# A change to a kernel

A Trainium2 kernel in raw Bass. Each change is traced through the code before it is run; then its result is given, and at the end why.

## The inputs

From the reference program:

~~~python
kernel_name = 'mk_conv_seq_d1_conv_nchw256_4bc06a'
_drawn_inputs = setup_inputs
def setup_inputs(seed: int = 0):
    np.random.seed(seed)
    _w = jnp.asarray
    def _rec_inputs():
        import jax
        import jax.numpy as jnp
        _gk = jax.random.key(seed)
        x = 7.22e-05 + 1 * jax.random.normal(jax.random.fold_in(_gk, 1), (32, 256, 32, 32), jnp.float32)
        return x
    x = _rec_inputs()
    def _L0_conv_setup():
        import jax, jax.numpy as jnp
        import numpy as np
        T_FRAME = 8
        BN_EPS = 1e-05
        def _conv1x1(x_flat, w, b):
            return jnp.einsum('oc,ncp->nop', w, x_flat) + b[None, :, None]
        key = jax.random.key(seed)
        ks = jax.random.split(key, 9)
        N, C, H, W = (32, 256, 32, 32)
        scale = 1.0 / np.sqrt(C)
        return {'x': jax.random.normal(ks[0], (N, C, H, W), dtype=jnp.float32), 'w1': jax.random.normal(ks[1], (C, C), dtype=jnp.float32) * scale, 'b1': jax.random.normal(ks[2], (C,), dtype=jnp.float32) * 0.01, 'w2': jax.random.normal(ks[3], (C, C), dtype=jnp.float32) * scale, 'b2': jax.random.normal(ks[4], (C,), dtype=jnp.float32) * 0.01, 'w0': jax.random.normal(ks[5], (C, C), dtype=jnp.float32) * scale, 'b0': jax.random.normal(ks[6], (C,), dtype=jnp.float32) * 0.01, 'gamma': jax.random.normal(ks[7], (C,), dtype=jnp.float32) * 0.1 + 1.0, 'beta': jax.random.normal(ks[8], (C,), dtype=jnp.float32) * 0.01}
    _L0_conv_all = _L0_conv_setup()
    _L0_conv_in = {k: v for k, v in _L0_conv_all.items() if k in ('w1', 'b1', 'w2', 'b2', 'w0', 'b0', 'gamma', 'beta', )}
    del _L0_conv_all
    return {
        "x": x,
        "L0_conv_w1": _L0_conv_in["w1"],
        "L0_conv_b1": _L0_conv_in["b1"],
        "L0_conv_w2": _L0_conv_in["w2"],
        "L0_conv_b2": _L0_conv_in["b2"],
        "L0_conv_w0": _L0_conv_in["w0"],
        "L0_conv_b0": _L0_conv_in["b0"],
        "L0_conv_gamma": _L0_conv_in["gamma"],
        "L0_conv_beta": _L0_conv_in["beta"],
    }
def setup_inputs(seed=0):
    import zlib
    import numpy as np
    out = dict(_drawn_inputs(seed))
    spreads = {}
    factors = {'L0_conv_b1': 8.0, 'L0_conv_b2': 8.0, 'L0_conv_b0': 8.0, 'L0_conv_beta': 8.0}
    for name, (base, spread) in spreads.items():
        noise = np.random.default_rng([zlib.crc32(name.encode()), seed]).standard_normal(out[name].shape)
        drawn = base * np.exp(spread * noise) if base else spread * noise
        out[name] = jnp.asarray(drawn.astype(out[name].dtype))
    for name, factor in factors.items():
        out[name] = (out[name] * factor).astype(out[name].dtype)
    return out
~~~

## The kernel

This version passes the check below. Parts that the changes do not touch are left out, as marked.

~~~python
from contextlib import ExitStack
import numpy as np
import concourse.bass as bass
from concourse import mybir
from concourse.alu_op_type import AluOpType as ALU
ACT = mybir.ActivationFunctionType
F32 = mybir.dt.float32
F32R = mybir.dt.float32r
AX_X = mybir.AxisListType.X
P = 128
T = 8
SBUF_START = 16640
EPS = 1e-5
# ... lines 14 to 49 stand in the diff
    step, eighth = divmod(k - LAG, STRIPS)
    return step, eighth // 4, eighth % 4 // 2, eighth % 2 == 1
def out_tiles(k):
    step, half, m, _ = out_quarter(k)
    if step == 0:
        return [(f, 4 * half + 2 * m + f) for f in range(2)]
    if step > 0:
        return [(step + 1, 4 * (step + 1) + 2 * half + m)]
    return [(T - 1, 4 * (T - 1) + 2 * half + m - N_OUT)]
def conv_attention_norm(nc, x, w1, b1, w2, b2, w0, b0, gamma, beta, out):
    N, C, H, W = x.shape
    HW = H * W
    VIDEOS = N // T
    assert C == 2 * P and HW == STRIPS * P and N % T == 0
    SCALE = float(C) ** -0.5
    CW = C + 2
    HALF = HW // 2
    x_d = x.rearrange("n (c p) h w -> n p c (h w)", p=P)
    out_d = out.rearrange("n (c p) h w -> n p c (h w)", p=P)
    attended_d = nc.dram_tensor("attended", (N, P, 2, HW), F32, kind="Internal").ap()
    with ExitStack() as ctx:
        def sem(name):
            return ctx.enter_context(nc.semaphore(name))
        places = {}
        top = [SBUF_START]
        def sb(name, shape, dt, at=None):
            size = int(np.prod(shape[1:])) * 4
            places[name] = top[0] if at is None else at
            if at is None:
                top[0] += -(-size // 32) * 32
            return nc.alloc_sbuf_tensor_at(name, shape, dt, offset=places[name])
        def psum(name, shape):
            return ctx.enter_context(nc.psum_tensor(name, shape, F32))
        stats = sb("stats", [P, 2, 2 * N, 6], F32)
        gamma_c = sb("gamma_c", [P, 2], F32)
        beta_c = sb("beta_c", [P, 2], F32)
        weights_loaded = sem("weights_loaded")
        ident_zero = sem("ident_zero")
        ident_ready = sem("ident_ready")
        prep_mm = sem("prep_mm")
        prep_hi = sem("prep_hi")
        prep_ready = sem("prep_ready")
        x_loaded = sem("x_loaded")
        x_hi = sem("x_hi")
        x_split = sem("x_split")
        scores_done = sem("scores_done")
        max_done = sem("max_done")
        shift_done = sem("shift_done")
# ... lines 98 to 111 stand in the diff
        out_copied = sem("out_copied")
        stats_done = sem("stats_done")
        out_stored = [sem(f"out_stored{i}") for i in range(STAGES)]
# ... lines 115 to 130 stand in the diff
        ident = sb("ident", [P, P], F32)
        r_all = sb("r_all", [P, T, STRIPS], F32)
        negmax = sb("negmax", [P, 2], F32)
        shift = sb("shift", [P, 2], F32)
        total = sb("total", [P, 2], F32)
        inverse = sb("inverse", [P, 2], F32)
        xh, xl = xs[:, :, 0], xs[:, :, 1]
# ... lines 138 to 148 stand in the diff
        pairs = [sb(f"pair{i}", [P, 2, 2, HW], F32, at=places[name] + k * FRAME) for i, (name, k) in enumerate(homes)]
        moments = sb("moments", [P, 2, 2], F32)
        varied = sb("varied", [P, 2], F32)
        root = sb("root", [P, 2], F32)
        guess = sb("guess", [P, 2], F32)
        error = sb("error", [P, 2], F32)
        gain = sb("gain", [P, 2], F32)
        offset = sb("offset", [P, 2], F32)
        chain = sem("chain")
        var_ready = sem("var_ready")
        root_ready = sem("root_ready")
        affine_ready = sem("affine_ready")
        pair_loaded = [sem(f"pair_loaded{i}") for i in range(RING)]
# ... lines 162 to 170 stand in the diff
            @block.gpsimd
            def _(pool):
                nc.gpsimd.memset(ident[:], 0.0).then_inc(ident_zero, 1)
# ... lines 174 to 200 stand in the diff
                            n = v * T + (frame if tile >= 0 else frame - T)
                            sp_.wait_ge(out_copied, nth(v, N_OUT, tile))
                            sp_.dma_start(attended_d[n][:, m, half * HALF:(half + 1) * HALF],
                                          stage[:, tile % STAGES, :]).then_inc(out_stored[tile % STAGES], 16)
                for k in range(HEAD):
                    slot(0, k, first=True)
                with sp_.Fori(0, VIDEOS - 1) as v:
                    for k in range(HEAD, SLOTS):
                        slot(v, k)
                    for k in range(HEAD):
# ... lines 211 to 222 stand in the diff
                        slot(end, k, last=True)
                    else:
                        slot(VIDEOS, k - SLOTS, tail=True)
# ... lines 226 to 233 stand in the diff
                with sp_.Fori(1, ROUNDS) as g:
                    for i in range(RING):
                        sp_.wait_ge(pair_stored[i], 16 * g)
                        load_pair(g * RING + i, i)
            @block.tensor
            def _(pe):
                def product(outs, weights, movings, start=True, stop=True):
                    n = len(weights)
                    for c, (w_hi, w_lo) in enumerate(weights):
                        for w, part in ((w_hi, 0), (w_hi, 1), (w_lo, 0)):
                            for h, o in enumerate(outs):
                                mm = nc.tensor.matmul(o, w, movings[c][h][part],
# ... lines 246 to 252 stand in the diff
                        nc.tensor.matmul(sp[0][:, i, 0:C], w1_s[:, o, span(i, i + 1)], w2_s[:, o, :],
                                         start=o == 0, stop=o == 1)
                for i in range(2):
                    for o in range(2):
                        nc.tensor.transpose(sp[1][:, i, span(o, o + 1)], w0_s[:, o, span(i, i + 1)], ident[:])
                for at, (w, b) in enumerate(((w2_s, b1_c), (w1_s, b2_c))):
                    for m in range(2):
                        for o in range(2):
                            nc.tensor.matmul(op[0][:, 2 * at + m:2 * at + m + 1], w[:, o, span(m, m + 1)],
                                             b[:, o:o + 1], start=o == 0, stop=o == 1)
                for o in range(2):
# ... lines 264 to 285 stand in the diff
                    halves = [slice(h * HALF, (h + 1) * HALF) for h in range(2)]
                    product([sp[BUFFER["scores", k]][:, h, :] for h in range(2)],
                            [(zh[:, c, a], zl[:, c, a]) for c in range(2)],
                            [[(xh[:, key, c, s], xl[:, key, c, s]) for s in halves] for c in range(2)]
                            ).then_inc(scores_done, 1)
                def make_z(v, frame):
# ... lines 292 to 301 stand in the diff
                                [(mh[:, c, span(m, m + 1)], ml[:, c, span(m, m + 1)]) for c in range(2)],
                                [[(xh[:, q, c, s], xl[:, q, c, s]) for s in halves] for c in range(2)]
                                ).then_inc(z_done, 1)
                def make_values(v, frame):
# ... lines 306 to 317 stand in the diff
                            mm = product([sp[BUFFER["values", index]][:, i, 0:CW]],
# ... lines 319 to 331 stand in the diff
                        if not second:
                            if m == 0:
                                pe.wait_ge(turned_split, nth(v, N_STRIP, STRIPS * step + 4 * half + 3))
                                pe.wait_ge(values_split, nth(v, N_VAL, 4 * (step + 1) + 3 if step >= 0 else -1))
# ... lines 336 to 363 stand in the diff
                    for k in range(HEAD, SLOTS):
                        slot(v, k)
                    for k in range(HEAD):
# ... lines 367 to 391 stand in the diff
                        act.wait_ge(z_done, nth(v, N_Z, index + m))
# ... lines 393 to 403 stand in the diff
                            if not (isinstance(v, int) and nth(v, N_OUT, tile - STAGES) <= 0):
# ... lines 405 to 439 stand in the diff
                    for k in range(HEAD, SLOTS):
                        slot(v, k)
                    for k in range(HEAD):
# ... lines 443 to 450 stand in the diff
                act.wait_ge(affine_ready, 1)
                def scale(n, i, g):
                    act.wait_ge(pair_loaded[i], 32 * (g + 1))
                    for c in range(2):
                        nc.scalar.activation(pairs[i][:, 0, c, :], pairs[i][:, 0, c, :], ACT.Identity,
                                             bias=offset[:, c:c + 1], scale=gain[:, c:c + 1]).then_inc(pair_scaled, 1)
# ... lines 457 to 463 left out
                with act.Fori(1, ROUNDS) as g:
                    for i in range(RING):
                        store(g * RING + i - 1, (i - 1) % RING)
                        scale(g * RING + i, i, g)
                store(N - 1, RING - 1)
                for i in range(RING):
                    act.wait_ge(pair_stored[i], 16 * ROUNDS)
            @block.vector
# ... lines 472 to 483 stand in the diff
                for j in range(2):
                    nc.vector.scalar_tensor_tensor(out=wvl[:, j, C:C + 1], in0=op[0][:, 2 + j:3 + j], scalar=SCALE,
                                                   in1=wvh[:, j, C:C + 1].bitcast(F32), op0=ALU.mult, op1=ALU.subtract)
                nc.vector.scalar_tensor_tensor(out=ml[:], in0=sp[0][:, :, 0:C], scalar=SCALE, in1=mh[:].bitcast(F32),
                                               op0=ALU.mult, op1=ALU.subtract)
                nc.vector.tensor_tensor(wvl[:, :, 0:C], sp[1][:, :, 0:C], wvh[:, :, 0:C].bitcast(F32),
                                        ALU.subtract).then_inc(prep_ready, 1)
# ... lines 491 to 517 stand in the diff
                        nc.vector.scalar_tensor_tensor(
# ... lines 519 to 529 stand in the diff
                        for frame, tile in out_tiles(k):
                            n = (v * T + (frame if tile >= 0 else frame - T)) * 2 + half
                            dve.wait_ge(out_copied, nth(v, N_OUT, tile))
                            nc.vector.bn_stats(stats[:, m, n, :], stage[:, tile % STAGES, :]).then_inc(stats_done, 1)
                def slot(v, k, first=False, last=False):
                    step, strip = divmod(k, STRIPS)
                    two = slice(k % 2, k % 2 + 1)
                    r = r_all[:, step, strip:strip + 1]
# ... lines 538 to 569 stand in the diff
                    for k in range(HEAD, SLOTS):
                        slot(v, k)
                    for k in range(HEAD):
# ... lines 573 to 579 stand in the diff
                def link(ins):
                    links[0] += 1
                    ins.then_inc(chain, 1)
                    dve.wait_ge(chain, links[0])
                dve.wait_ge(stats_done, VIDEOS * N_OUT)
                for c in range(2):
                    link(nc.vector.bn_aggr(moments[:, c, :], stats[:, c, :, :].rearrange("p n s -> p (n s)")))
                nc.vector.tensor_scalar(varied[:], moments[:, :, 1], EPS, None, ALU.add).then_inc(var_ready, 1)
                dve.wait_ge(root_ready, 1)
                link(nc.vector.reciprocal(guess[:], root[:]))
                for _ in range(2):
                    link(nc.vector.tensor_tensor(error[:], guess[:], guess[:], ALU.mult))
                    link(nc.vector.tensor_tensor(error[:], error[:], varied[:], ALU.mult))
                    link(nc.vector.tensor_scalar(error[:], error[:], -0.5, 1.5, ALU.mult, ALU.add))
                    link(nc.vector.tensor_tensor(guess[:], guess[:], error[:], ALU.mult))
                link(nc.vector.tensor_tensor(gain[:], guess[:], gamma_c[:], ALU.mult))
                link(nc.vector.tensor_tensor(error[:], gain[:], moments[:, :, 0], ALU.mult))
                nc.vector.tensor_tensor(offset[:], beta_c[:], error[:], ALU.subtract).then_inc(affine_ready, 1)
                with dve.Fori(0, ROUNDS) as g:
                    for i in range(RING):
                        for c in range(2):
                            dve.wait_ge(pair_scaled, 2 * (g * RING + i) + c + 1)
                            nc.vector.tensor_tensor(pairs[i][:, 0, c, :], pairs[i][:, 0, c, :], pairs[i][:, 1, c, :],
                                                    ALU.add).then_inc(pair_summed, 1)
# ... lines 604 to 620 left out
~~~

## The check

Each version is built for the chip and then run in the instruction-level simulator with its race detector on. The run must end, and the outputs must be finite and agree with the reference within bounds. A version can fail by a data race, a semaphore race, a deadlock, NaN or inf, wrong values, a read of memory that it has not written, or a refusal by the build. The simulator fills memory that was never written with NaN and refuses most reads of bytes that still belong to an earlier tile.

## Change 1, to the kernel above

~~~diff
--- before.py
+++ after.py
@@ -14,36 +14,44 @@
 STEPS = T - 1
 STRIPS = 8
 SLOTS = STEPS * STRIPS
-LAG = 5
-HEAD = 9
+BLOCK = 32
+CARRY = 4
+LAG = 8
+HEAD = 12
 XRING = 3
-STAGES = 4
+STAGES = 2
 N_STRIP = SLOTS
+N_PAIR = SLOTS // 4
 N_Z = 2 * STEPS
 N_VAL = 4 * T
 N_SPLIT = 2 * T
 N_OUT = 4 * T
+CARRIED = 16 * 16
 def nth(v, per_video, index):
     return v * per_video + (index + 1)
+def values_frame(k, last=False):
+    step, strip = divmod(k, STRIPS)
+    if k == SLOTS - 1:
+        return None if last else T
+    return step + 1 if strip == (STRIPS - 1 if step < 2 else 4) else None
+def nth_by_two(v, per_video, index):
+    assert per_video % 2 == 0 and index % 2 == 1
+    return (v * (per_video // 2) + (index + 1) // 2) * 2
 def units_of_slot(k):
     units = [("scores", k)]
     step, strip = divmod(k, STRIPS)
     if strip == STRIPS - 1:
         units += [("z", 2 * (step + 1) + m) for m in range(2)]
-    if strip == 4:
-        units += [("values", 4 * (step + 1) + j) for j in range(4)]
-    if k == SLOTS - 2:
-        units += [("values", N_VAL + j) for j in range(4)]
+    frame = values_frame(k)
+    if frame is not None:
+        units += [("values", 4 * frame + j) for j in range(4)]
     return units
+BUFFERS = 3
 UNITS = [u for k in range(SLOTS) for u in units_of_slot(k)]
-assert len(UNITS) % 2 == 0
-BUFFER = {u: n % 2 for n, u in enumerate(UNITS)}
-BUFFER |= {("values", j): BUFFER["values", N_VAL + j] for j in range(4)}
-BUFFER |= {("z", m): BUFFER["z", N_Z + m] for m in range(2)}
-def before_in_buffer(unit, last):
-    n = UNITS.index(unit) - 2
-    while last and UNITS[n][0] == "values" and UNITS[n][1] >= N_VAL:
-        n -= 2
+assert len(UNITS) % BUFFERS == 0
+BUFFER = {u: n % BUFFERS for n, u in enumerate(UNITS)}
+def before_in_buffer(unit):
+    n = UNITS.index(unit) - BUFFERS
     kind, index = UNITS[n]
     return (kind, index) if n >= 0 else (kind, index - {"scores": N_STRIP, "z": N_Z, "values": N_VAL}[kind])
 def out_quarter(k):
@@ -98,14 +106,14 @@
         exp_done = sem("exp_done")
         recip_done = sem("recip_done")
         probs_done = sem("probs_done")
-        turned = sem("turned")
+        flipped = sem("flipped")
+        carried = [sem(f"carried{i}") for i in range(2)]
         turned_hi = sem("turned_hi")
         turned_split = sem("turned_split")
         z_done = sem("z_done")
         z_hi = sem("z_hi")
         z_split = sem("z_split")
         values_done = sem("values_done")
-        values_added = sem("values_added")
         values_hi = sem("values_hi")
         values_split = sem("values_split")
         out_done = sem("out_done")
@@ -115,16 +123,17 @@
         xs = sb("xs", [P, XRING, 2, 2, HW], F32R)
         zs = sb("zs", [P, 2, 2, HW], F32R)
         vs = sb("vs", [P, 2, 2, STRIPS, C], F32R)
-        ps = sb("ps", [P, 2, 2, STRIPS, HALF], F32R)
-        probs = sb("probs", [P, 2, HW], F32)
-        raw = sb("raw", [P, 2, HW], F32)
-        vsum = sb("vsum", [P, 2, 2, CW], F32)
+        ps = sb("ps", [P, 2, 2, HALF // BLOCK, STRIPS, BLOCK], F32R)
+        Q = sb("Q", [P, 2, P // BLOCK, 2, STRIPS, BLOCK], F32)
+        turned = sb("turned", [P, 2 * P // BLOCK, STRIPS, BLOCK], F32)
+        probs = sb("probs", [P, HW], F32)
         stage = sb("stage", [P, STAGES, HALF], F32)
         mh = sb("mh", [P, 2, C], F32R)
         ml = sb("ml", [P, 2, C], F32R)
         wvh = sb("wvh", [P, 2, CW], F32R)
         wvl = sb("wvl", [P, 2, CW], F32R)
-        vbias = sb("vbias", [P, 2, CW], F32)
+        r_bias = sb("r_bias", [P, 1], F32)
+        b0_c = sb("b0_c", [P, 2], F32)
         u_c = sb("u_c", [P, 2], F32)
         b1_c = sb("b1_c", [P, 2], F32)
         b2_c = sb("b2_c", [P, 2], F32)
@@ -138,11 +147,10 @@
         zh, zl = zs[:, 0], zs[:, 1]
         vh, vl = vs[:, :, 0], vs[:, :, 1]
         ph, pl = ps[:, :, 0], ps[:, :, 1]
-        sp = [psum(f"sp{i}", [P, 2, HALF]) for i in range(2)]
-        tp = psum("tp", [P, STRIPS, P])
+        sp = [psum(f"sp{i}", [P, 2, HALF]) for i in range(BUFFERS)]
         op = [psum(f"op{i}", [P, HALF]) for i in range(2)]
         FRAME = 2 * HW * 4
-        homes = [("xs", 0), ("vs", 0), ("xs", 2), ("xs", 4), ("zs", 0), ("ps", 0), ("ps", 2), ("probs", 0)]
+        homes = [("xs", 0), ("xs", 2), ("vs", 0), ("xs", 4), ("zs", 0), ("Q", 0), ("ps", 0), ("ps", 2)]
         RING = len(homes)
         ROUNDS = N // RING
         assert N % RING == 0
@@ -162,9 +170,16 @@
         pair_scaled = sem("pair_scaled")
         pair_summed = sem("pair_summed")
         pair_stored = [sem(f"pair_stored{i}") for i in range(RING)]
-        w1_s = probs[:, 0, 0:2 * C].rearrange("p (t c) -> p t c", t=2)
-        w2_s = probs[:, 0, 2 * C:4 * C].rearrange("p (t c) -> p t c", t=2)
-        w0_s = probs[:, 1, 0:2 * C].rearrange("p (t c) -> p t c", t=2)
+        w1_s, w2_s, w0_s = [sb(name, [P, 2, C], F32, at=places["Q"] + n * 2 * C * 4)
+                            for n, name in enumerate(("w1_s", "w2_s", "w0_s"))]
+        def strip_of(parts, k):
+            blocks = parts.shape[1]
+            first = k % 2 + (8 * (k // 2 % 2) if blocks == HALF // BLOCK else 0)
+            return parts[:, first:first - k % 2 + 8:2].rearrange("p i j s -> p i (j s)")
+        def arrival(k):
+            return turned[:] if k // 2 % 2 == 0 else strips_landing[:, (k // 4) % 2]
+        landing = sb("landing", [P, XRING, 2, 2, HW], F32, at=places["xs"])[:, :, 1]
+        strips_landing = sb("strips_landing", list(ps.shape), F32, at=places["ps"])[:, :, 1]
         def span(a, b):
             return slice(a * P, b * P)
         with nc.Block() as block:
@@ -174,27 +189,60 @@
                 pool.wait_ge(ident_zero, 1)
                 nc.gpsimd.affine_select(out=ident[:], in_=ident[:], compare_op=ALU.not_equal, fill=1.0,
                                         base=0, pattern=[[-1, P]], channel_multiplier=1).then_inc(ident_ready, 1)
+                def turned_lo_of(v, k):
+                    half = (k // 4) % 2
+                    pool.wait_ge(turned_hi, nth(v, N_STRIP, k))
+                    nc.gpsimd.tensor_tensor(strip_of(pl[:, half], k), strip_of(arrival(k), k),
+                                            strip_of(ph[:, half].bitcast(F32), k), ALU.subtract
+                                            ).then_inc(turned_split, 1)
+                for k in range(CARRY, HEAD):
+                    turned_lo_of(0, k - CARRY)
+                with pool.Fori(0, VIDEOS - 1) as v:
+                    for k in range(HEAD, SLOTS):
+                        turned_lo_of(v, k - CARRY)
+                    for k in range(HEAD):
+                        turned_lo_of(v + 1, k - CARRY)
+                for k in range(HEAD, SLOTS + CARRY):
+                    turned_lo_of(VIDEOS - 1, k - CARRY)
             @block.sync
             def _(sp_):
                 for dst, src in ((w1_s, w1), (w2_s, w2), (w0_s, w0)):
-                    sp_.dma_start(dst, src.rearrange("(t p) c -> p t c", p=P)).then_inc(weights_loaded, 16)
+                    sp_.dma_start(dst[:], src.rearrange("(t p) c -> p t c", p=P)).then_inc(weights_loaded, 16)
                 with nc.allow_non_contiguous_dma(reason="five columns of 256 numbers"):
-                    for dst, src in ((b1_c, b1), (b2_c, b2), (gamma_c, gamma), (beta_c, beta)):
+                    for dst, src in ((b1_c, b1), (b2_c, b2), (b0_c, b0), (gamma_c, gamma), (beta_c, beta)):
                         sp_.dma_start(dst[:], src.rearrange("(t p) -> p t", p=P)).then_inc(weights_loaded, 16)
-                for j in range(2):
-                    sp_.dma_start(vbias[:, j, 0:C], b0.partition_broadcast(P)).then_inc(weights_loaded, 16)
-                sp_.dma_start(raw[:], x_d[0]).then_inc(x_loaded, 16)
-                sp_.wait_ge(x_split, 2)
-                sp_.dma_start(raw[:], x_d[1]).then_inc(x_loaded, 16)
+                def load_x(v, frame):
+                    sp_.dma_start(landing[:, frame % T % XRING], x_d[v * T + frame]).then_inc(x_loaded, 16)
+                def carry(v, k, first):
+                    flips = nth(v, N_STRIP, k)
+                    if k // 2 % 2 == 0:
+                        free, count = turned_split, nth_by_two(v, N_STRIP, k - 4)
+                    else:
+                        free, count = out_done, nth_by_two(v, N_OUT, out_tiles(k)[-1][1]) if not first or k >= LAG else 0
+                    sp_.wait_ge(flipped, flips)
+                    if not (isinstance(v, int) and count <= 0):
+                        sp_.wait_ge(free, count)
+                    to = arrival(k)
+                    base = to.shape[1] - 2 * P // BLOCK if k // 2 % 2 else 0
+                    for i in range(P // BLOCK):
+                        for j in range(P // BLOCK):
+                            sp_.dma_start(
+                                to[BLOCK * j:BLOCK * (j + 1), base + 2 * i:base + 2 * i + 2],
+                                Q[BLOCK * i:BLOCK * (i + 1), k // 2 % 2, j]).then_inc(carried[k // 2 % 2], 16)
                 def load_pair(n, i):
                     sp_.dma_start(pairs[i][:, 0], attended_d[n]).then_inc(pair_loaded[i], 16)
                     sp_.dma_start(pairs[i][:, 1], x_d[n]).then_inc(pair_loaded[i], 16)
                 def slot(v, k, first=False, last=False, tail=False):
                     step, strip = divmod(k, STRIPS)
-                    load = step + 2 if strip == 2 else T + 1 if k == SLOTS - 2 else None
-                    if load is not None and not tail and not (last and load >= T):
-                        sp_.wait_ge(x_split, nth(v, N_SPLIT, 2 * load - 1))
-                        sp_.dma_start(raw[:], x_d[v * T + load]).then_inc(x_loaded, 16)
+                    if not tail:
+                        if strip == 0:
+                            sp_.wait_ge(z_done, nth(v, N_Z, 2 * step + 1))
+                            load_x(v, step + 1)
+                        if k % 2 == 1:
+                            carry(v, k, first)
+                        if k == SLOTS - 5 and not last:
+                            sp_.wait_ge(x_split, nth(v, N_SPLIT, 2 * 7 + 1))
+                            load_x(v, T)
                     _, half, m, second = out_quarter(k)
                     if second and not (first and k < LAG):
                         for frame, tile in out_tiles(k):
@@ -211,12 +259,12 @@
                         slot(v + 1, k)
                 end = VIDEOS - 1
                 left = {
-                    STRIPS * 6: [(0, z_done, nth(end, N_Z, 2 * 6 + 1))],
-                    STRIPS * 6 + LAG: [(1, out_done, nth(end, N_OUT, 4 * 6 + 3)),
-                                       (2, values_done, nth(end, N_VAL, 4 * 7 + 3))],
-                    SLOTS: [(3, scores_done, VIDEOS * N_STRIP), (4, scores_done, VIDEOS * N_STRIP)],
-                    SLOTS + 1: [(5, out_done, nth(end, N_OUT, 4 * 7 + 1)), (6, out_done, nth(end, N_OUT, 4 * 7 + 1)),
-                                (7, turned, VIDEOS * N_STRIP)],
+                    STRIPS * 6: [(0, [(z_done, nth(end, N_Z, 2 * 6 + 1))])],
+                    SLOTS - 3: [(1, [(values_done, nth(end, N_VAL, 4 * 7 + 3))])],
+                    SLOTS: [(2, [(out_done, nth(end, N_OUT, 4 * 6 + 3))]),
+                            (3, [(scores_done, VIDEOS * N_STRIP)]), (4, [])],
+                    SLOTS + 3: [(5, [(c, VIDEOS * N_PAIR * CARRIED) for c in carried])],
+                    SLOTS + 4: [(6, [(out_done, nth(end, N_OUT, 4 * 7 + 1))]), (7, [])],
                 }
                 for k in range(HEAD, SLOTS + LAG):
                     if k < SLOTS:
@@ -226,8 +274,9 @@
                     if k == STRIPS * 6:
                         for s in out_stored:
                             sp_.wait_ge(s, 16 * end * N_OUT // STAGES)
-                    for i, done, count in left.get(k, []):
-                        sp_.wait_ge(done, count)
+                    for i, waits in left.get(k, []):
+                        for done, count in waits:
+                            sp_.wait_ge(done, count)
                         load_pair(i, i)
                 for s in out_stored:
                     sp_.wait_ge(s, 16 * VIDEOS * N_OUT // STAGES)
@@ -246,7 +295,7 @@
                                                       start=start and c == 0 and part == 0 and w is w_hi,
                                                       stop=stop and c == n - 1 and w is w_lo)
                     return mm
-                pe.wait_ge(weights_loaded, 16 * 9)
+                pe.wait_ge(weights_loaded, 16 * 8)
                 pe.wait_ge(ident_ready, 1)
                 for i in range(2):
                     for o in range(2):
@@ -264,22 +313,19 @@
                     mm = nc.tensor.matmul(op[0][:, 4:5], b1_c[:, o:o + 1].to_broadcast([P, P]),
                                           b2_c[:, o:o + 1], start=o == 0, stop=o == 1)
                 mm.then_inc(prep_mm, 1)
-                def wait_buffer(v, unit, last=False):
-                    kind, index = before_in_buffer(unit, last)
+                def wait_buffer(v, unit):
+                    kind, index = before_in_buffer(unit)
                     if kind == "scores":
                         if not (isinstance(v, int) and nth(v, N_STRIP, index) <= 0):
                             pe.wait_ge(exp_done, nth(v, N_STRIP, index))
                     elif kind == "z":
                         pe.wait_ge(z_split, nth(v, N_Z, index))
                     else:
-                        pe.wait_ge(values_added, nth(v, N_VAL, index))
-                def scores(v, k, last):
+                        pe.wait_ge(values_split, nth(v, N_VAL, index))
+                def scores(v, k):
                     step, strip = divmod(k, STRIPS)
                     key = max(step - 1, 0) % XRING
-                    if isinstance(v, int) and v == 0 and k < 2:
-                        pe.wait_ge(values_added, 4)
-                    else:
-                        wait_buffer(v, ("scores", k), last)
+                    wait_buffer(v, ("scores", k))
                     if strip == 0:
                         pe.wait_ge(z_split, nth(v, N_Z, 2 * step + 1))
                     a = span(strip, strip + 1)
@@ -292,10 +338,7 @@
                     for m in range(2):
                         index = 2 * frame + m
                         q = frame % STEPS % XRING
-                        if index >= 2:
-                            wait_buffer(v, ("z", index))
-                        else:
-                            pe.wait_ge(prep_ready, 1)
+                        wait_buffer(v, ("z", index))
                         pe.wait_ge(x_split, nth(v, N_SPLIT, 2 * (frame if frame < STEPS else T) + 1))
                         halves = [slice(h * HALF, (h + 1) * HALF) for h in range(2)]
                         product([sp[BUFFER["z", index]][:, h, :] for h in range(2)],
@@ -306,12 +349,7 @@
                     q = frame % T % XRING
                     for j in range(4):
                         index = 4 * frame + j
-                        if index >= 4:
-                            wait_buffer(v, ("values", index))
-                        elif j >= 2:
-                            pe.wait_ge(values_added, j - 1)
-                        else:
-                            pe.wait_ge(z_split, 2)
+                        wait_buffer(v, ("values", index))
                         pe.wait_ge(x_split, nth(v, N_SPLIT, 2 * frame + 1))
                         for i in range(2):
                             a = span(2 * j + i, 2 * j + i + 1)
@@ -319,13 +357,6 @@
                                          [(xh[:, q, c, a], xl[:, q, c, a]) for c in range(2)],
                                          [[(wvh[:, c, :], wvl[:, c, :])] for c in range(2)])
                         mm.then_inc(values_done, 1)
-                def turn(v, k):
-                    pe.wait_ge(probs_done, nth(v, N_STRIP, k))
-                    if not (isinstance(v, int) and nth(v, N_STRIP, k - 1) <= 0):
-                        pe.wait_ge(turned_split, nth(v, N_STRIP, k - 1))
-                    for j in range(STRIPS):
-                        tr = nc.tensor.transpose(tp[:, j, :], probs[:, k % 2, span(j, j + 1)], ident[:])
-                    tr.then_inc(turned, 1)
                 def attend(v, k):
                     step, half, m, second = out_quarter(k)
                     for frame, tile in out_tiles(k):
@@ -336,28 +367,26 @@
                             if not (isinstance(v, int) and nth(v, N_OUT, tile - 2) <= 0):
                                 pe.wait_ge(out_copied, nth(v, N_OUT, tile - 2))
                         gs = range(4 * second, 4 * second + 4)
-                        mm = product([op[tile % 2][:, :]],
+                        mm = product([op[tile % 2][:].rearrange("p (n s) -> p n s", s=BLOCK)],
                                      [(vh[:, frame % 2, g, span(m, m + 1)], vl[:, frame % 2, g, span(m, m + 1)])
                                       for g in gs],
-                                     [[(ph[:, half, g, :], pl[:, half, g, :])] for g in gs],
+                                     [[(ph[:, half, :, g, :], pl[:, half, :, g, :])] for g in gs],
                                      start=not second, stop=second)
                         if second:
                             mm.then_inc(out_done, 1)
                 def slot(v, k, first=False, last=False):
                     step, strip = divmod(k, STRIPS)
-                    scores(v, k, last)
+                    scores(v, k)
                     if strip == STRIPS - 1 and not (last and step == STEPS - 1):
-                        make_z(v, step + 1 if step < STEPS - 1 else STEPS)
-                    if not (first and k == 0):
-                        turn(v, k - 1)
+                        make_z(v, step + 1)
                     if not (first and k < LAG):
                         attend(v, k)
-                    if strip == 4:
-                        make_values(v, step + 1)
-                    if k == SLOTS - 2 and not last:
-                        make_values(v, T)
-                make_z(0, 0)
-                make_values(0, 0)
+                    frame = values_frame(k, last)
+                    if frame is not None:
+                        make_values(v, frame)
+                pe.wait_ge(prep_ready, 1)
+                make_z(-1, STEPS)
+                make_values(-1, T)
                 for k in range(HEAD):
                     slot(0, k, first=True)
                 with pe.Fori(0, VIDEOS - 1) as v:
@@ -367,25 +396,23 @@
                         slot(v + 1, k)
                 for k in range(HEAD, SLOTS):
                     slot(VIDEOS - 1, k, last=True)
-                turn(VIDEOS, -1)
                 for k in range(LAG):
                     attend(VIDEOS, k)
             @block.scalar
             def _(act):
+                act.dma_start(landing[:, 0], x_d[0]).then_inc(x_loaded, 16)
                 act.wait_ge(prep_mm, 1)
                 nc.scalar.activation(mh[:], sp[0][:, :, 0:C], ACT.Copy, scale=SCALE).then_inc(prep_hi, 1)
                 nc.scalar.activation(wvh[:, :, 0:C], sp[1][:, :, 0:C], ACT.Copy).then_inc(prep_hi, 1)
                 def split_x(v, frame, c):
+                    q = frame % T % XRING
                     act.wait_ge(x_loaded, 16 * nth(v, T, frame))
-                    if frame == T:
-                        act.wait_ge(scores_done, nth(v, N_STRIP, SLOTS - 5))
-                    elif not (isinstance(v, int) and nth(v, N_STRIP, STRIPS * (frame - 1) - 1) <= 0):
-                        act.wait_ge(scores_done, nth(v, N_STRIP, STRIPS * (frame - 1) - 1))
-                    nc.scalar.activation(xh[:, frame % T % XRING, c, :], raw[:, c, :], ACT.Copy).then_inc(x_hi, 1)
+                    nc.scalar.activation(xh[:, q, c, :], landing[:, q, c, :], ACT.Copy).then_inc(x_hi, 1)
                 def values_hi_of(v, frame):
                     for j in range(4):
-                        act.wait_ge(values_added, nth(v, N_VAL, 4 * frame + j))
-                        nc.scalar.activation(vh[:, frame % 2, 2 * j:2 * j + 2, :], vsum[:, j % 2, :, 0:C],
+                        act.wait_ge(values_done, nth(v, N_VAL, 4 * frame + j))
+                        nc.scalar.activation(vh[:, frame % 2, 2 * j:2 * j + 2, :],
+                                             sp[BUFFER["values", 4 * frame + j]][:, :, 0:C],
                                              ACT.Copy).then_inc(values_hi, 1)
                 def z_hi_of(v, index):
                     for m in range(2):
@@ -393,11 +420,13 @@
                         nc.scalar.activation(zh[:, m, :], sp[BUFFER["z", index + m]][:].rearrange("p a b -> p (a b)"),
                                              ACT.Identity, bias=u_c[:, m:m + 1]).then_inc(z_hi, 1)
                 def turned_hi_of(v, k):
-                    half, strip = (k // 4) % 2, k % 4
-                    act.wait_ge(turned, nth(v, N_STRIP, k))
-                    nc.scalar.activation(ph[:, half, :, span(strip, strip + 1)], tp[:], ACT.Copy).then_inc(turned_hi, 1)
+                    act.wait_ge(carried[k // 2 % 2], CARRIED * nth(v, N_PAIR, k // 4))
+                    if k % 4 == 0 and not (isinstance(v, int) and v == 0 and k + CARRY - 1 < LAG):
+                        act.wait_ge(out_done, nth(v, N_OUT, out_tiles(k + CARRY - 1)[-1][1]))
+                    nc.scalar.activation(strip_of(ph[:, (k // 4) % 2], k), strip_of(arrival(k), k), ACT.Copy
+                                         ).then_inc(turned_hi, 1)
                 def copy_out(v, k):
-                    _, _, _, second = out_quarter(k)
+                    _, _, m, second = out_quarter(k)
                     if second:
                         for _, tile in out_tiles(k):
                             act.wait_ge(out_done, nth(v, N_OUT, tile))
@@ -405,35 +434,39 @@
                                 act.wait_ge(out_stored[tile % STAGES],
                                             16 * (v * (N_OUT // STAGES) + (tile - tile % STAGES) // STAGES))
                                 act.wait_ge(stats_done, nth(v, N_OUT, tile - STAGES))
-                            nc.scalar.activation(stage[:, tile % STAGES, :], op[tile % 2][:], ACT.Copy
-                                                 ).then_inc(out_copied, 1)
+                            for r in range(2):
+                                copy = nc.scalar.activation(
+                                    stage[:, tile % STAGES, span(2 * r, 2 * r + 2)].rearrange(
+                                        "p (k i s) -> p i k s", k=2, s=BLOCK),
+                                    op[tile % 2][:, span(2 * r, 2 * r + 2)].rearrange(
+                                        "p (i k s) -> p i k s", k=2, s=BLOCK),
+                                    ACT.Identity, bias=b0_c[:, m:m + 1])
+                            copy.then_inc(out_copied, 1)
                 def slot(v, k, first=False, last=False):
                     step, strip = divmod(k, STRIPS)
                     act.wait_ge(shift_done, nth(v, N_STRIP, k))
-                    if not (first and k < 2):
-                        act.wait_ge(turned, nth(v, N_STRIP, k - 2))
-                    nc.scalar.activation(probs[:, k % 2, :], sp[BUFFER["scores", k]][:].rearrange("p a b -> p (a b)"),
+                    if not (first and k < 1):
+                        act.wait_ge(flipped, nth(v, N_STRIP, k - 1))
+                    nc.scalar.activation(probs[:], sp[BUFFER["scores", k]][:].rearrange("p a b -> p (a b)"),
                                          ACT.Exp, bias=shift[:, k % 2:k % 2 + 1],
                                          accum_out=total[:, k % 2:k % 2 + 1]).then_inc(exp_done, 1)
                     if strip == STRIPS - 1 and not (last and step == STEPS - 1):
                         z_hi_of(v, 2 * (step + 1))
-                    if not (first and k == 0):
-                        turned_hi_of(v, k - 1)
+                    if not (first and k < CARRY):
+                        turned_hi_of(v, k - CARRY)
                     if not (first and k < LAG):
                         copy_out(v, k)
-                    if strip == 4:
-                        values_hi_of(v, step + 1)
-                    if k == SLOTS - 2 and not last:
-                        values_hi_of(v, T)
-                    if strip < 2:
-                        split_x(v, step + 1, strip)
-                    if k in (SLOTS - 4, SLOTS - 3) and not last:
-                        split_x(v, T, k - (SLOTS - 4))
+                    frame = values_frame(k, last)
+                    if frame is not None:
+                        values_hi_of(v, frame)
+                    if strip in (1, 2):
+                        split_x(v, step + 1, strip - 1)
+                    if k in (SLOTS - 3, SLOTS - 2) and not last:
+                        split_x(v, T, k - (SLOTS - 3))
                 for c in range(2):
-                    act.wait_ge(x_loaded, 16)
-                    nc.scalar.activation(xh[:, 0, c, :], raw[:, c, :], ACT.Copy).then_inc(x_hi, 1)
-                z_hi_of(0, 0)
-                values_hi_of(0, 0)
+                    split_x(0, 0, c)
+                z_hi_of(-1, 2 * STEPS)
+                values_hi_of(-1, T)
                 for k in range(HEAD):
                     slot(0, k, first=True)
                 with act.Fori(0, VIDEOS - 1) as v:
@@ -443,8 +476,9 @@
                         slot(v + 1, k)
                 for k in range(HEAD, SLOTS):
                     slot(VIDEOS - 1, k, last=True)
-                turned_hi_of(VIDEOS, -1)
                 for k in range(LAG):
+                    if k < CARRY:
+                        turned_hi_of(VIDEOS, k - CARRY)
                     copy_out(VIDEOS, k)
                 act.wait_ge(var_ready, 1)
                 nc.scalar.activation(root[:], varied[:], ACT.Sqrt).then_inc(root_ready, 1)
@@ -472,12 +506,10 @@
             def _(dve):
                 nc.vector.memset(wvh[:, :, CW - 1:CW].bitcast(F32), 0.0)
                 nc.vector.memset(wvl[:, :, CW - 1:CW].bitcast(F32), 0.0)
-                dve.wait_ge(weights_loaded, 16 * 9)
-                nc.vector.memset(vbias[:, :, CW - 1:CW], 0.0)
                 dve.wait_ge(prep_mm, 1)
                 nc.vector.tensor_scalar(u_c[:], op[0][:, 0:2], SCALE, None, ALU.mult)
+                nc.vector.tensor_scalar(r_bias[:], op[0][:, 4:5], SCALE, None, ALU.mult)
                 for j in range(2):
-                    nc.vector.tensor_scalar(vbias[:, j, C:C + 1], op[0][:, 4:5], SCALE, None, ALU.mult)
                     nc.vector.tensor_scalar(wvh[:, j, C:C + 1], op[0][:, 2 + j:3 + j], SCALE, None, ALU.mult
                                             ).then_inc(prep_hi, 1)
                 dve.wait_ge(prep_hi, 4)
@@ -491,27 +523,17 @@
                 def split_x(v, frame, c):
                     q = frame % T % XRING
                     dve.wait_ge(x_hi, nth(v, N_SPLIT, 2 * frame + c))
-                    nc.vector.tensor_tensor(xl[:, q, c, :], raw[:, c, :], xh[:, q, c, :].bitcast(F32),
+                    nc.vector.tensor_tensor(xl[:, q, c, :], landing[:, q, c, :], xh[:, q, c, :].bitcast(F32),
                                             ALU.subtract).then_inc(x_split, 1)
                 def values_of(v, frame):
-                    def add(j):
-                        index = 4 * frame + j
-                        dve.wait_ge(values_done, nth(v, N_VAL, index))
-                        if index >= 2:
-                            dve.wait_ge(values_split, nth(v, N_VAL, index - 2))
-                        nc.vector.tensor_tensor(vsum[:, j % 2, :, :], sp[BUFFER["values", index]][:, :, 0:CW],
-                                                vbias[:], ALU.add).then_inc(values_added, 1)
-                    def lo(j):
+                    for j in range(4):
+                        values = sp[BUFFER["values", 4 * frame + j]]
                         dve.wait_ge(values_hi, nth(v, N_VAL, 4 * frame + j))
-                        nc.vector.tensor_copy(r_all[:, frame % T, 2 * j:2 * j + 2], vsum[:, j % 2, :, C])
-                        nc.vector.tensor_tensor(vl[:, frame % 2, 2 * j:2 * j + 2, :], vsum[:, j % 2, :, 0:C],
+                        nc.vector.tensor_scalar(r_all[:, frame % T, 2 * j:2 * j + 2], values[:, :, C], r_bias[:], None,
+                                                ALU.add)
+                        nc.vector.tensor_tensor(vl[:, frame % 2, 2 * j:2 * j + 2, :], values[:, :, 0:C],
                                                 vh[:, frame % 2, 2 * j:2 * j + 2, :].bitcast(F32),
                                                 ALU.subtract).then_inc(values_split, 1)
-                    add(0)
-                    for j in range(4):
-                        if j < 3:
-                            add(j + 1)
-                        lo(j)
                 def z_lo_of(v, index):
                     for m in range(2):
                         dve.wait_ge(z_hi, nth(v, N_Z, index + m))
@@ -519,11 +541,6 @@
                             out=zl[:, m, :], in0=sp[BUFFER["z", index + m]][:].rearrange("p a b -> p (a b)"),
                             scalar=u_c[:, m:m + 1], in1=zh[:, m, :].bitcast(F32), op0=ALU.add,
                             op1=ALU.subtract).then_inc(z_split, 1)
-                def turned_lo_of(v, k):
-                    half, a = (k // 4) % 2, span(k % 4, k % 4 + 1)
-                    dve.wait_ge(turned_hi, nth(v, N_STRIP, k))
-                    nc.vector.tensor_tensor(pl[:, half, :, a], tp[:], ph[:, half, :, a].bitcast(F32),
-                                            ALU.subtract).then_inc(turned_split, 1)
                 def statistics(v, k):
                     _, half, m, second = out_quarter(k)
                     if second:
@@ -538,32 +555,35 @@
                     dve.wait_ge(scores_done, nth(v, N_STRIP, k))
                     nc.vector.tensor_reduce(negmax[:, two], sp[BUFFER["scores", k]][:].rearrange("p a b -> p (a b)"),
                                             AX_X, ALU.max, negate=True).then_inc(max_done, 1)
+                    if strip == 0:
+                        dve.wait_ge(values_split, nth(v, N_VAL, 4 * step + 3))
                     dve.wait_ge(max_done, nth(v, N_STRIP, k))
                     nc.vector.scalar_tensor_tensor(out=shift[:, two], in0=negmax[:, two], scalar=r, in1=r,
                                                    op0=ALU.subtract, op1=ALU.add).then_inc(shift_done, 1)
-                    if strip == STRIPS - 1 and not (last and step == STEPS - 1):
-                        z_lo_of(v, 2 * (step + 1))
                     dve.wait_ge(exp_done, nth(v, N_STRIP, k))
                     nc.vector.reciprocal(inverse[:, two], total[:, two]).then_inc(recip_done, 1)
                     dve.wait_ge(recip_done, nth(v, N_STRIP, k))
-                    nc.vector.tensor_scalar(probs[:, k % 2, :], probs[:, k % 2, :], inverse[:, two], None,
-                                            ALU.mult).then_inc(probs_done, 1)
-                    if not (first and k == 0):
-                        turned_lo_of(v, k - 1)
+                    nc.vector.tensor_scalar(probs[:], probs[:], inverse[:, two], None, ALU.mult).then_inc(probs_done, 1)
+                    dve.wait_ge(probs_done, nth(v, N_STRIP, k))
+                    if not (isinstance(v, int) and nth(v, N_PAIR, k // 4 - 1) <= 0):
+                        dve.wait_ge(carried[k // 2 % 2], CARRIED * nth(v, N_PAIR, k // 4 - 1))
+                    nc.vector.transpose(Q[:, k // 2 % 2, :, k % 2].rearrange("p jj j s -> p j jj s"), probs[:]
+                                        ).then_inc(flipped, 1)
+                    if strip == STRIPS - 1 and not (last and step == STEPS - 1):
+                        z_lo_of(v, 2 * (step + 1))
                     if not (first and k < LAG):
                         statistics(v, k)
-                    if strip == 4:
-                        values_of(v, step + 1)
-                    if k == SLOTS - 2 and not last:
-                        values_of(v, T)
-                    if strip < 2:
-                        split_x(v, step + 1, strip)
-                    if k in (SLOTS - 4, SLOTS - 3) and not last:
-                        split_x(v, T, k - (SLOTS - 4))
+                    frame = values_frame(k, last)
+                    if frame is not None:
+                        values_of(v, frame)
+                    if strip in (1, 2):
+                        split_x(v, step + 1, strip - 1)
+                    if k in (SLOTS - 3, SLOTS - 2) and not last:
+                        split_x(v, T, k - (SLOTS - 3))
                 for c in range(2):
                     split_x(0, 0, c)
-                z_lo_of(0, 0)
-                values_of(0, 0)
+                z_lo_of(-1, 2 * STEPS)
+                values_of(-1, T)
                 for k in range(HEAD):
                     slot(0, k, first=True)
                 with dve.Fori(0, VIDEOS - 1) as v:
@@ -573,7 +593,6 @@
                         slot(v + 1, k)
                 for k in range(HEAD, SLOTS):
                     slot(VIDEOS - 1, k, last=True)
-                turned_lo_of(VIDEOS, -1)
                 for k in range(LAG):
                     statistics(VIDEOS, k)
                 links = [0]
~~~

### Trace

1. The diff, in order.
- Constants and helpers: `LAG` 5→8, `HEAD` 9→12, `CARRY = 4`, `STAGES` 4→2, `BUFFERS = 3`, `CARRIED = 256`, `N_PAIR = 14`. `values_frame` picks the slot for values. `out_quarter` and `out_tiles` keep their text.
- Semaphores: `flipped` and `carried[0..1]` come in; `turned` and `values_added` go.
- SBUF: `Q`, a new tensor `turned`, single `probs`, `stage` of 2, `r_bias`, `b0_c`; weights alias `Q`, and `landing` and `strips_landing` alias `xs` and `ps`. `raw`, `vsum` and `vbias` go. PSUM: three `sp`, two `op`, no `tp`.
- Pool: `turned_lo_of`. Sync: `load_x`, `carry`, new `left` table.
- PE: `turn` removed, strided `ph`/`pl` operands, z and values of frame 0 made as frame 8 of video -1.
- ACT: `turned_hi_of` delayed by `CARRY`, two copies per output tile with the bias.
- DVE: `transpose` into `Q`, values split straight from PSUM.

2. Does SBUF fit? In bytes: 16640 + stats 3072 + 64 = 19776; xs 49152 → 68928; zs 16384 → 85312; vs 32768 → 118080; ps 65536 → 183616; Q 16384 → 200000; turned 8192 → 208192; probs 4096 → 212288; stage 4096 → 216384; mh and ml 4096 → 220480; wvh and wvl 4160 → 224640; five columns 160 → 224800; ident 512, r_all 256, four columns 128, the tail tensors 224 → 225920. The limit is 229376, so 3456 bytes remain. PSUM: 3·2 + 2 = 8 banks, exactly full.

3. Unit rotation. Units: 56 scores, 14 z, and values frames 1..8 at four each = 32; 102 in all, and 102 % 3 = 0. The last seven are scores 55 (n=95), z 14 (96), z 15 (97), values 32..35 (98..101). For `make_z(-1, STEPS)` the units before are scores 53 and 54, counts -2 and -1, skipped. Values 33 waits `z_split` 1, values 34 waits 2, values 35 waits `values_split` 1. `prep_ready` is waited before all of them, which frees `sp[0]` and `sp[1]`. Closed.

4. Startup data. `weights_loaded` now gets 3 + 5 = 8 DMAs, matching `16 * 8`. `b0_c` is among them, and ACT reads it only after `out_done`, downstream of PE's wait. `r_bias` is written after `prep_mm` and before `prep_ready`. `Q` overlays the weights, whose last PE reads precede `prep_mm`, which DVE waits for. Closed.

5. Layout of the transpose. DVE transposes 32×32 blocks only, as the Trainium skill states on the VectorE page. Thus `Q[32i+s, pair, jj, par, g, q]` holds query 32i+q, key 128g+32jj+s. `carry` moves it to partition 32j+s, block 2i+par (+8 for the odd pair), giving key 32j+s of strip g. `copy_out` turns (i k s) back into (k i s) for each r: query 256r+128k+32i+s. Correct. Whether the builder accepts differently shaped views in `nc.vector.transpose` is not settled by the printed lines; each side has 1024 elements per partition.

6. Could the carries race? Pair (4,5) reuses `carried[0]` and `Q[:, 0]`. DVE slot 4 waits `carried[0]` ≥ 256·1 before its transpose, and `carry(5)` waits `flipped` 6. So all 16 earlier DMAs have completed in full. `turned` is reused after `turned_split` 2. The odd pair in `strips_landing` waits `out_done` of `out_tiles(k)`: k=11 gives tile 3, the last reader of half 0 in step 0. Closed.

7. x ring and v ring. `load_x(v, step+1)` waits z of the step, so scores of the step before have finished with key step-2. `load_x(v, T)` at k=51 overwrites q=0, frame 6, whose z and values are finished; step 6 keys are frame 5, q=2. Values frame 2 at k=15 overwrites frame 0's slot, and ACT has waited `out_done` of tiles 6 and 7 in `copy_out(15)` first. Closed.

8. Output ring. `stage` has two places. Tile 2 waits `out_stored[0]` ≥ 16 and `stats_done` nth(0) = 1. The negative tile -4 gives 16·(16v-2), a whole number of earlier stores. Closed.

9. The wait guarding `ph` before ACT overwrites a half: `if k % 4 == 0 ... act.wait_ge(out_done, nth(v, N_OUT, out_tiles(k + CARRY - 1)[-1][1]))`. First trips: strips 0 and 4 skip it, since 3 and 7 are below 8. Strip 8: out_tiles(11), divmod(3, 8) = (0, 3), tile 3, half 0. Strip 12: divmod(7, 8) = (0, 7), tile 7, half 1. Strip 48: divmod(43, 8) = (5, 3), tile 25. All are correct.

10. What of strip 52? It is never called by that number: `turned_hi_of(v, k - CARRY)` reaches only 51 at slot 55. Strip 52 is treated in `slot(v + 1, 0)` as k = -4. Since -4 % 4 = 0 and v+1 is not the integer 0, the wait is emitted. It asks for out_tiles(-1): divmod(-9, 8) = (-2, 7), so half 1, m 1. `out_tiles` has one branch for every step ≤ -1: `4 * (T - 1) + 2 * half + m - N_OUT` = 28 + 2 + 1 - 32 = -1. The slot counted from the old video is 55, whose tile is 4·6 + 3 = 27, or -5. The count wanted was 32(v+1) - 4; the count emitted is nth(v+1, 32, -1) = 32(v+1).

11. Can `out_done` reach 32 with ACT standing in slot(1, 0)? Tile 31 of video 0 is issued by PE in attend(1, 6) and (1, 7). Half 1 there begins at attend(1, 4), tile 30, with step -1, half 1: `pe.wait_ge(turned_split, nth(v, N_STRIP, STRIPS * step + 4 * half + 3))` = nth(1, 56, -8+4+3) = 56. Pool raises `turned_split` for strip 52 only after `turned_hi` nth(1, 56, -4) = 53, and ACT raises that after the wait in question. Thus `turned_split` stops at 52, `out_done` at no more than 30, and ACT waits for 32. Nothing else increments either semaphore.

12. Does another path release it? PE also needs `exp_done` for later scores, which the same blocked ACT queue supplies. The first video reaches this point: its head, middle and slot 55 use only nonnegative strips. The cycle ACT → `out_done` → PE → `turned_split` → Pool → `turned_hi` → ACT holds on every schedule.

13. Weighing. Space, unit rotation, layout and the traced rings close. The remaining doubt is an earlier refusal over the shape of the transpose operands. The certain fault is the boundary wait of step 10, met as video 0 hands over to video 1. The forecast is that the run stops with every engine waiting.

Verdict before the run: it deadlocks (chance of passing: 3 in 100).

### Result

The version deadlocked.

~~~text
DeadlockException: Deadlock detected!
simulate(): machine quiescent with 33 timeline(s) still parked — deadlock:
  core 0 I-11075: parked on SemWait { wait: SyncWait { sync_type: semaphore, id: 115, ant_name: Some("flipped"), wait_mode: sem_ge_reg, wait_value: None, wait_reg: Some("SP_tmp_1384") }, receive_overhead_ns: 0 }
  core 0 I-309: parked on SemWait { wait: SyncWait { sync_type: semaphore, id: 118, ant_name: Some("turned_hi"), wait_mode: sem_ge_reg, wait_value: None, wait_reg: Some("Pool_tmp_306") }, receive_overhead_ns: 35 }
  core 0 I-4724: parked on SemWait { wait: SyncWait { sync_type: semaphore, id: 112, ant_name: Some("exp_done"), wait_mode: sem_ge_reg, wait_value: None, wait_reg: Some("PE_tmp_4721") }, receive_overhead_ns: 29 }
  core 0 I-7765: parked on SemWait { wait: SyncWait { sync_type
~~~

## Trying a fix

Steps 10 and 11 found this: Pool parked on `turned_hi`, PE on `exp_done` and SP on `flipped` all depend on the blocked ACT queue. The message is cut before any ACT line. The repair makes `out_tiles` itself return -5 for slot -1, curing both callers, loop and tail.

~~~diff
--- before.py
+++ after.py
@@ -64,5 +64,5 @@
     if step > 0:
         return [(step + 1, 4 * (step + 1) + 2 * half + m)]
-    return [(T - 1, 4 * (T - 1) + 2 * half + m - N_OUT)]
+    return [(T + step, 4 * (T + step) + 2 * half + m - N_OUT)]
 def conv_attention_norm(nc, x, w1, b1, w2, b2, w0, b0, gamma, beta, out):
     N, C, H, W = x.shape
~~~

For step -1 the formula is unchanged. For step -2 it gives frame 6 and tile -5, so strip 52 waits for count 32(v+1) - 4, which `copy_out` at slot 55 has already awaited. The tail call with `VIDEOS` gets 124 instead of 128. No space or semaphore is added. The remaining risk is a race or wrong values in the later videos or the tail, which the deadlock hid; the printed counts there close, so a pass is likely. Chance of passing: 86 in 100.

The patched version passed the check.

The patched version passed, so the loop and the tail both run to the end without a race and with right values in the simulator; it was not run on a chip. The patch cures the fault: the wait now names tile -5, the tile that ACT has just copied. It gives up no overlap and no part of the change. No printed call reaches a step below -2, so the line needs no further case.

## Why change 1 failed

The rule, from the order of the queues in the code, is that a wait must not name work that needs something issued behind that same wait. Here the overwrite of half 1 has to wait only for its last reader, the quarter that ends in slot 55.

The kernel before the change had the same return line. Its printed calls passed `k` from 0, so `k - LAG` was at least -5 and every negative step was -1, the one step for which the line was right.

A chip would hang too: the Trainium skill's page on debugging hangs lists unsatisfiable semaphore waits as a cause (not run).

The trace in hindsight. The forecast was right, and by the real cause. Step 10 decided it, and step 11 closed the cycle. Step 11 names `turned_split` as what holds PE, and step 12 adds `exp_done`. The message shows PE on `exp_done`, which by the printed counts `scores(1, 4)` meets just before `attend(1, 4)`, since it needs the exponential of slot (1, 1). Either wait closes a cycle through the same ACT wait. Step 5's doubt over the shapes of `nc.vector.transpose` is settled: the build accepted them, since the run reached the simulator. The pass of the patched version, with one return line changed, bears out the layout of step 5 and the closed rings of steps 6 to 8.

To carry over. When a deeper software pipeline makes a helper run at negative indices across a loop boundary, evaluate it at each argument that the earlier calls never passed, the most negative included. Compare the awaited count with what the other engines can reach while the waiting one stands still.
